# A change to a kernel

A Trainium2 kernel in raw Bass. Each change is traced through the code before it is run; then its result is given, and at the end why.

## The kernel

This version passes the check below. Parts that the changes do not touch are left out, as marked.

~~~python
from contextlib import ExitStack
import math
import concourse.bass as bass
from concourse import mybir
P = 128
D = 256
KC = D // P
B, S = 2, 2048
T = B * S
TT = T // P
G4 = 4
NCH = TT // G4
CW = G4 * P
# ... lines 14 to 23 left out
NB = 2048
# ... lines 25 to 39 left out
K_S = 1024.0
GRAM_S = 64.0
# ... lines 42 to 46 left out
def build(nc, a, out):
    with ExitStack() as ctx:
# ... lines 49 to 79 left out
        xT = [f16(reg_x, h * 4096, 4096).rearrange("p (k t) -> p k t", k=KC) for h in range(2)]
# ... lines 81 to 95 left out
        gram = [sb(f"gram{h}", [P, KC, D], F16) for h in range(2)]
# ... lines 97 to 135 left out
        att = reg_w[:, 0:1024].rearrange("p (r c) -> p r c", c=CW)
        ah = f16(reg_w, 1024, 1024).rearrange("p (r c) -> p r c", c=CW)
        al = f16(reg_w, 2048, 1024).rearrange("p (r c) -> p r c", c=CW)
# ... lines 139 to 145 left out
        sx_sg = kb1[:, 0:2048].bitcast(F32).rearrange("p (r c) -> p r c", c=CW)
        cross_h = kb1[:, 2048:4096].rearrange("p (b t e) -> p b t e", b=4, e=E)
        sx_t1 = reg_v[:, 0:1024].rearrange("p (r c) -> p r c", c=CW)
        sx_hh = reg_v[:, 1024:2048].rearrange("p (r c) -> p r c", c=CW)
        sx_hT = [f16(reg_v, 2048 + h * 1024, 1024).rearrange("p (r e c) -> p r e c", r=2, c=CW) for h in range(2)]
# ... lines 151 to 189 left out
        sums = ctx.enter_context(nc.psum_tensor("sums", [P, 4 * 512], F32))
        bank = ([ctx.enter_context(nc.psum_tensor(f"bank{i}", [P, 512], F32)) for i in range(4)] +
                [sums[:, i * 512:(i + 1) * 512] for i in range(4)])
        s_bank, a_bank = bank[:4], bank[4:]
# ... lines 194 to 204 left out
        KN = NB // P // 2
        kn = [[f16(reg_x, h * 4096 + k * 2048, 1024).rearrange("p (n d) -> p n d", d=D) for k in range(KC)]
# ... lines 207 to 221 left out
        def first_step(c):
            return isinstance(c, int) and c == 0
# ... lines 224 to 260 left out
        gram_mm, gram_hi, gram_lo = sem("gram_mm"), sem("gram_hi"), sem("gram_lo")
        tn_step, tn_sum, tn_dma, tn_made = sem("tn_step"), sem("tn_sum"), sem("tn_dma"), sem("tn_made")
        jobs = []
        def job(need, blocks, hi, lo, scale):
            jobs.append((need, blocks, hi, lo, scale))
        def blk(x3, t, k):
            return x3[:, t, k * P:(k + 1) * P]
        for n, w in enumerate((st_wq, st_wk)):
# ... lines 269 to 287 left out
        EX_AT = {4 + 2 * n: n for n in range(EX_JOBS)}
# ... lines 289 to 295 left out
        late_k = [[kbT[h][:, q * KN + 4 * n:q * KN + 4 * n + 4, :, :].rearrange("p n k c -> p (n k) c")
                   for n in range(2)] for h in (1, 0) for q in range(KC)]
        late = [to for c in range(S // CW) for to in [late_w[c]] + late_k[c]]
# ... lines 299 to 301 left out
        LATE_AT = {S // P * c + LATE_STEPS[n]: LATE_PER * c + n for c in range(S // CW) for n in range(LATE_PER)}
# ... lines 303 to 306 left out
        def w_bank(n):
            return a_bank[n % 3]
# ... lines 309 to 319 left out
        pj = {n: sem(f"pj_{n}") for n in ("mm", "mv", "ve", "rs", "nmr", "qkn", "vhi", "vlo", "tr", "qhi", "qlo")}
# ... lines 321 to 349 left out
        vb_hi, vb_lo = sem("vb_hi"), sem("vb_lo")
# ... lines 351 to 354 left out
        class Mix:
            def __init__(self, nch, nt, stat, mov, pass1, second, pass2, func, scale, bias, split):
                self.nch, self.nt = nch, nt
                self.side = bias is not None
# ... lines 359 to 373 left out
            def s_ps(self, j):
                if not self.side:
# ... lines 376 to 385 left out
        THREE = ((0, 0), (1, 0), (0, 1))
        at_mix = [Mix(S // CW, S // P,
                      lambda part, k, j: qkT[part][:, KC + k, j * P:(j + 1) * P],
                      lambda part, k, c: qkT[part][:, k, bass.ds(c * CW, CW)],
                      THREE, lambda part, j: vp[part][:, j, :], THREE,
                      ACT.Sigmoid, 1.0 / (X_S * X_S * math.sqrt(D)), lambda j: nlogs[:, 0:1], ATT_S)
                  for b in range(B)]
        ff_mix = Mix(NCH, FF // P,
                     lambda part, k, j: w1T[:, j, k, :],
                     lambda part, k, c: xT[part][:, k, bass.ds(c * CW, CW)],
                     ((0, 0), (0, 1)), lambda part, j: w2T[:, j, :], ((0, 0), (1, 0)),
                     ACT.Gelu, 1.0 / X_S, lambda j: b1c[:, j:j + 1], GE_S)
        bk_mix = Mix(NCH, NB // P,
                     lambda part, k, j: kbT[part][:, j, k, :],
                     lambda part, k, c: qsT[part][:, k, bass.ds(c * CW, CW)],
                     THREE, lambda part, j: vb[part][:, j, :], THREE,
                     ACT.Gelu, 1.0 / (QS_S * K_S), None, GE_S)
        bk_b2, bk_tanh, bk_silu = sem("bk_b2"), sem("bk_tanh"), sem("bk_silu")
        block = ctx.enter_context(nc.Block())
        end_x = [(ln["lo"], at(2 * NCH - 1)), (w_lo, WP_SLOT)]
        end_ex = [(ex["lo"], at(EX_JOBS - 1)), (ex["hi"], at(EX_JOBS - 1))]
        end_pj = [[(pj[n], at((b + 1) * (S // P) - 1)) for n in ("qlo", "vlo")] for b in range(B)]
        end_sc = [(q, 16 * TT) for q in xr_st]
        end_sh = [(shx["ev"], at(SX - 1)), (shx["lo"], at(SX - 1)), (rt_done, 1), (w_lo, W_SLOTS)]
        end_rt = [(rt_done, 2)]
        end_mo = [(rex["ev"], at(NSLOT_T // 2 - 1))] + [(q, 16 * (NSLOT_T // 4) + 16) for q in rex_st]
        end_late = [(tn_made, 2), (kn_step, 3 * KC)]
        VB_N = NB // P // NCH
# ... lines 414 to 419 stand in the diff
        @block.sync
        def _(sp):
            def load(dst, src, name, **how):
                sp.dma_start(dst, src, **how).then_inc(ld[name], 16)
            for q in shx_st + rex_st + cb_st + [q for m in mx_st for q in m]:
                sp.sem_inc(q, 16)
            def load_x_all(c):
                sp.dma_start(x_all[:, c, :, :], x_c[c]).then_inc(x_ld[c], 16)
            load_x_all(0)
            load_x_all(1)
            load(st_rw, a["L0_ffn_router_weight"], "rw")
            load_x_all(2)
            load(st_wq, rows(a["L0_attn_Wq"]), "qk")
            load(st_wk, rows(a["L0_attn_Wk"]), "qk")
            load(st_wo, rows(a["L0_attn_Wo"]), "o_v")
            load(st_wv, rows(a["L0_attn_Wv"]), "o_v")
            load(bvf[:, :], a["L0_attn_bv"].rearrange("(t p) -> p t", p=P), "vb", allow_slow_non_contiguous=True)
            load_x_all(3)
# ... lines 438 to 449 left out
            for n, name in enumerate(("L0_attn_bq", "L0_attn_bk")):
# ... lines 451 to 473 left out
            def load_xr(c, i, g, more):
                if not first_step(g):
# ... lines 476 to 502 left out
            def late_piece(n):
                if n < 8:
                    load(st_k[:, 2 * n:2 * n + 2, :], rows(a["L1_attn_k"])[:, 2 * n:2 * n + 2, :], "bank")
                elif n < 12:
                    r = slice(2 * (n - 8), 2 * (n - 8) + 2)
# ... lines 508 to 587 left out
            final = store_mix(bk_mix, out_c, 0, lambda i: fbuf[i])
            def out_halves(c, i):
                for h in range(2):
                    sp.wait_ge(bk_mix.evac_done, at(bk_mix.ch(c)) + h)
                    sp.dma_start(out_c[c][:, 2 * h:2 * h + 2, :], fbuf[i][:, 2 * h:2 * h + 2, :]
                                 ).then_inc(bk_mix.stored[i], 16)
# ... lines 594 to 601 left out
            sp.wait_ge(bk_mix.stored[0], bk_mix.st(NCH // 2))
            sp.wait_ge(bk_mix.stored[1], bk_mix.st(NCH // 2) + 16)
        @block.gpsimd
        def _(pool):
# ... lines 606 to 635 left out
            def bias_row(b):
                pool.wait_ge(rt_mm, NCH)
                pool.wait_ge(shx["gu"], at(SX // B * (b + 1) - 1))
                for h in range(2):
                    pool.memset(xT[h][0:1, 0, b * S:(b + 1) * S], 0.0 if h else X_S).then_inc(ones_row, 1)
# ... lines 641 to 666 left out
            def second_round():
                gate(pool, end_mix(at_mix[0]))
                pool.wait_ge(ld["bank"], 16 * 8)
                for k in range(KC):
                    src = st_k[:, k * KN:(k + 1) * KN, :]
                    pool.tensor_scalar(kn[0][k], src, K_S, None, ALU.mult).then_inc(kn_step, 1)
                    pool.wait_ge(kn_step, 3 * k + 1)
                    pool.tensor_scalar(src, src, K_S, None, ALU.mult).then_inc(kn_step, 1)
                    pool.wait_ge(kn_step, 3 * k + 2)
                    pool.tensor_tensor(kn[1][k], src, kn[0][k], ALU.subtract).then_inc(kn_step, 1)
# ... lines 677 to 696 left out
            for b in range(B):
# ... lines 698 to 701 left out
                def qk_rows(c, i, g, more):
# ... lines 703 to 714 left out
                    elif b == 1 and c < YR * TOPK:
# ... lines 716 to 749 left out
        def _(pe):
# ... lines 751 to 754 left out
            def turn_weights(s):
# ... lines 756 to 761 left out
                elif s < WP_SLOT:
                    need, blocks = jobs[s - 1][0:2]
# ... lines 764 to 767 left out
                    for n, b in enumerate(blocks):
                        mm = pe.transpose(w_bank(s)[:, n * P:(n + 1) * P], b, ident[:, :])
                else:
                    pe.wait_ge(w_lo, WO_SLOT + 1)
                    pe.wait_ge(nat_lo, 1)
                    for k in range(KC):
                        for n, (m, (x, y)) in enumerate([(m, p) for m in range(KC) for p in THREE]):
# ... lines 775 to 785 left out
            def route(c):
                pe.wait_ge(ln["lo"], at(2 * c + 1))
                pe.wait_ge(w_lo, RW + 1)
                for m in range(G4):
                    for n, (k, (x, y)) in enumerate([(k, p) for k in range(KC) for p in THREE]):
                        mm = pe.matmul(a_bank[3][:, bass.ds((c * G4 + m) * E, E)],
                                       xT[x][:, k, bass.ds(c * CW + m * P, P)], rwT[y][:, k, :],
# ... lines 793 to 804 left out
            def counts():
                pe.wait_ge(rt_sel, 1)
                pe.wait_ge(w_lo, W_SLOTS)
                for k in range(4):
                    mm = pe.matmul(a_bank[3][:, k:k + 1], sel_h[:, k * P:(k + 1) * P], ones_h[:, 0:1],
                                   start=True, stop=True)
                mm.then_inc(rt_cnt, 1)
                pe.matmul(a_bank[2][:, :], before_h[:, :], sel_h[:, :], start=True, stop=False)
            def counts_ahead():
                pe.wait_ge(rt_col, 1)
                pe.wait_ge(cross_made, 4)
                for k in range(4):
                    pe.matmul(a_bank[3][:, E:2 * E], cnt_cols[:, k, :], same_eh[:, :], start=(k == 0), stop=(k == 3))
                for k in range(4):
                    mm = pe.matmul(a_bank[2][:, :], cnt_cols[:, k, :],
                                   cross_h[:, k, :, :].rearrange("p t e -> p (t e)"), start=False, stop=(k == 3))
                mm.then_inc(rt_cnt, 1)
            def project(b, t, i):
# ... lines 823 to 826 left out
                for n, (k, (x, y)) in enumerate([(k, p) for k in range(KC) for p in THREE]):
                    mm = pe.matmul(s_bank[i % 4][:, :], xT[x][:, k, bass.ds(b * S + t * P, P)], wqkT[y][:, k, :],
                                   start=(n == 0), stop=(n == 5))
                pe.wait_ge(pj["vlo"], at(first_t + t - 2))
                v_ps = a_bank[2 + i % 2][:, 0:D]
                for n, (k, (x, y)) in enumerate([(k, p) for k in range(KC) for p in THREE]):
                    mm = pe.matmul(v_ps, xT[x][:, k, bass.ds(b * S + t * P, P)], wpT[y][:, k, :],
# ... lines 834 to 842 left out
            def shared_expert():
                def gate_up(c, e):
                    pe.wait_ge(shx["h"], at(2 * c + e - 2))
                    for half in range(2):
                        for n, (kc, (x, y)) in enumerate([(kc, q) for kc in range(KC) for q in THREE]):
                            mm = pe.matmul(s_bank[2 * e + half][:, :], gu[x][:, E + e, kc, half * IM:(half + 1) * IM],
                                           xT[y][:, kc, c * CW:(c + 1) * CW], start=(n == 0), stop=(n == 5))
                    mm.then_inc(shx["gu"], 1)
                def down(c):
                    pe.wait_ge(shx["lo"], at(2 * c + 1))
                    for h in range(2):
                        pe.wait_ge(shx["ev"], at(2 * (c - 1) + h))
                        for q in (2 * h, 2 * h + 1):
                            for n, (e, (x, y)) in enumerate([(e, q2) for e in range(2) for q2 in THREE]):
                                mm = pe.matmul(a_bank[h][:, (q % 2) * D:(q % 2 + 1) * D],
# ... lines 858 to 884 left out
            def routed_experts():
# ... lines 886 to 892 left out
                def gate_up(c, i, es):
                    pe.wait_ge(rex["xl"], at(c))
                    pe.wait_ge(rex["h"], at(c - 2))
                    for m in range(2):
                        for n, (kc, (x, y)) in enumerate([(kc, q) for kc in range(KC) for q in THREE]):
# ... lines 898 to 901 left out
                def down(c, i, es):
                    pe.wait_ge(rex["lo"], at(c))
                    pe.wait_ge(rex["ev"], at(c - 2))
                    for m in range(2):
                        for n, (x, y) in enumerate(THREE):
                            mm = pe.matmul(a_bank[i][:, m * D:(m + 1) * D], ex_buf[3][x][:, i, m * P:(m + 1) * P],
# ... lines 908 to 929 left out
            def split_expert(k):
                if k in EX_AT:
                    need, blocks, _ = ex_job(EX_AT[k])
                    pe.wait_ge(ld[need], 32)
                    pe.wait_ge(ex["lo"], at(EX_AT[k] - 1))
                    for n, w in enumerate(blocks):
                        mm = pe.transpose(bank[3][:, n * P:(n + 1) * P], w, ident[:, :])
                    mm.then_inc(ex["turned"], 1)
            def beside_first(k):
                split_expert(k)
                if k == S // CW * (S // P) - 2:
                    pe.wait_ge(mx_act, at(at_mix[0].step(S // CW - 1, S // P - 2)))
# ... lines 942 to 952 left out
            def first(m, c, j, tile_ready=None, chunk_ready=None, cols=None):
                k = m.step(c, j)
                s_ps, back = m.s_ps(j)
                if first_step(c) and tile_ready:
                    tile_ready(j)
                if chunk_ready and j == 0:
                    chunk_ready(c)
                pe.wait_ge(m.act_done, at(k - back))
                seq = [(kc, q) for kc in range(KC) for q in m.pass1]
                for n, (kc, (x, y)) in enumerate(seq):
                    mm = pe.matmul(s_ps[:, :], m.stat(x, kc, j), m.mov(y, kc, c if cols is None else cols),
                                   start=(n == 0), stop=(n == len(seq) - 1))
                mm.then_inc(m.first_done, 1)
            def attention_loop(m, tile_ready, rows_ready, beside):
                def second(c, j):
                    k = m.step(c, j)
                    pe.wait_ge(m.lo_done, at(k))
                    rows_ready(j)
                    if j == 0:
                        pe.wait_ge(m.evac_read, at(m.ch(c - 2)))
                    for q in range(G4):
                        for n, (x, y) in enumerate(m.pass2):
                            mm = pe.matmul(sums[:, bass.ds((c & 1) * (2 * 512) + q * D, D)],
# ... lines 976 to 978 left out
                                           skip_group_check=True)
                    mm.then_inc(m.second_done, 1)
                with pe.Fori(0, m.nch) as c:
                    for j in range(m.nt):
                        if j + 2 < m.nt:
                            tile_ready(j + 2)
                            first(m, c, j + 2)
                        else:
                            with pe.If_lt(pe.to_reg(c), m.nch - 1):
                                first(m, c + 1, j + 2 - m.nt, cols=(c + 1) & (m.nch - 1))
                        second(c, j)
                        beside(c, j)
            def mix(m, at_step=None, tile_ready=None, rows_ready=None, chunk_ready=None, sums_free=None, side=None,
                    head=2, ahead=None):
                def second(c, i, j):
                    k = m.step(c, j)
                    pe.wait_ge(m.lo_done, at(k))
                    if first_step(c) and rows_ready:
                        rows_ready(j)
                    if j == 0:
                        pe.wait_ge(m.evac_read, at(m.ch(c - 2)))
                        if sums_free:
                            sums_free(c)
                    for q in range(G4):
                        for n, (x, y) in enumerate(m.pass2):
                            part = (ah, al)[x]
                            mm = pe.matmul(a_bank[2 * i + q // 2][:, (q % 2) * D:(q % 2 + 1) * D],
                                           part[:, j % 4, q * P:(q + 1) * P], m.second(y, j),
                                           start=(j == 0 and n == 0 and q % 2 == 0),
                                           stop=(j == m.nt - 1 and n == len(m.pass2) - 1 and q % 2 == 1),
                                           skip_group_check=True)
                        if q == 1 and m is bk_mix and isinstance(c, int) and c == NCH - 1 and j == m.nt - 1:
                            mm.then_inc(m.second_done, 1)
                    mm.then_inc(m.second_done, 1)
                def chunk(c, i, g, more):
                    for j in range(m.nt):
                        if j + 2 < m.nt:
                            first(m, c, j + 2, tile_ready, chunk_ready)
                        elif more or i == 0:
                            first(m, c + 1, j + 2 - m.nt, tile_ready, chunk_ready)
                        elif ahead:
                            ahead(j + 2 - m.nt)
                        second(c, i, j)
                        if at_step:
                            at_step(m.nt * c + j)
                        if side:
                            side(c, i, j)
                by(pe, m.nch, 2, chunk, head=head)
# ... lines 1027 to 1029 left out
            for b in range(B):
# ... lines 1031 to 1034 left out
                def tile_ready(j):
# ... lines 1036 to 1039 left out
                def rows_ready(j):
# ... lines 1041 to 1043 left out
                def turn_qk(t, i, g, more):
                    if more or i == 0:
                        project(b, t + 3, i + 3)
                    if not more and i >= 2:
                        first(at_mix[b], 0, i - 2, tile_ready)
# ... lines 1049 to 1057 left out
                if b == 0:
                    mix(at_mix[b], beside_first, tile_ready, rows_ready)
                else:
                    attention_loop(at_mix[b], tile_ready, rows_ready, turn_late)
                before = end_mix(at_mix[b])
                if b == 0:
                    pe.wait_ge(mx_act, at(at_mix[0].step(S // CW - 1, S // P - 1)))
                    gate(pe, end_ex)
                    routed_experts()
                    before = []
            pe.wait_ge(mx_evac, at(at_mix[1].ch(S // CW - 2)))
            def rows_turned(c):
                pe.wait_ge(q4["l1"], at(2 * c + 1))
            def turn_x(c, b, ps):
                pe.wait_ge(q4["xn"], at(c))
                for m in range(2):
                    for k in range(KC):
                        mm = pe.transpose(ps[:, k * D + m * P:k * D + (m + 1) * P],
                                          xn_rows(c)[:, 2 * b + m, k * P:(k + 1) * P], ident[:, :])
                mm.then_inc(q4["t1"], 1)
            def turn_queries(c, b, ps):
                pe.wait_ge(q4["qs"], at(c))
                for m in range(2):
                    for k in range(KC):
                        mm = pe.transpose(ps[:, k * D + m * P:k * D + (m + 1) * P],
                                          qs[:, 2 * b + m, k * P:(k + 1) * P], ident[:, :])
# ... lines 1084 to 1090 stand in the diff
                if j in (0, 2) and c + 1 < NCH and not (first_step(c) and j == 0):
                    if j:
                        pe.wait_ge(q4["l1"], at(2 * (c + 1)))
                    else:
                        pe.wait_ge(q4["l1"] if c < 2 else q4["l2"], at(1 if c < 2 else 2 * (c - 2) + 1))
                    turn_x(c + 1, j // 2, s_bank[3])
                if j in (4, 6) and c:
                    if j == 6:
                        pe.wait_ge(q4["l2"], at(2 * (c - 1)))
                    elif c + 1 < NCH:
                        pe.wait_ge(q4["l1"], at(2 * (c + 1) + 1))
                    else:
                        pe.wait_ge(q4["l2"], at(2 * (c - 2) + 1))
                    turn_queries(c - 1, j // 2 - 2, s_bank[3])
                gram_products(c, i, j)
            def gram_products(c, i, j):
                if not 2 <= j < 2 + G4:
                    return
# ... lines 1109 to 1119 stand in the diff
                pe.wait_ge(q4["l2"], at(2 * c + 1))
            def fourth_free(j):
                if j == 3:
                    pe.wait_ge(q4["l2"], at(2 * (NCH - 2) + 1))
            def open_bank(j):
                pe.wait_ge(mx_act, at(ff_mix.step(NCH - 1, FF // P - 2)))
# ... lines 1126 to 1132 stand in the diff
            def beside_bank(c, i, j):
                if first_step(c) and j == 5:
                    pe.wait_ge(mx_read, at(ff_mix.ch(NCH - 1)))
                    for b in range(2):
# ... lines 1137 to 1145 stand in the diff
                gram_part(ps, y, [m for m in range(NB // P) if m % KN < 2], True, False)
            pe.wait_ge(late_out, len(late))
            for b in range(2):
                turn_x(0, b, s_bank[2 + b])
            others = [m for m in range(NB // P) if m % KN >= 2]
            gram_part(cross_ps, 1, others, False, True).then_inc(gram_mm, 1)
# ... lines 1152 to 1160 stand in the diff
            for j in range(2):
                first(ff_mix, 0, j, None, rows_turned)
# ... lines 1163 to 1169 stand in the diff
                  pj["qkn"], pj["vhi"], pj["qhi"], mx_act)
            def copy(out_ap, in_ap, scale, done):
                act.activation(out_ap, in_ap, ACT.Copy, scale=scale).then_inc(done, 1)
            act.wait_ge(consts, 1)
            act.activation(thr[:, 0:1], onesf[:, 0:1], ACT.Identity, bias=nlogs[:, 0:1], scale=nlogs[:, 0:1])
            def weights_hi(s):
                if s == BIAS_SLOT:
                    act.wait_ge(ld["small"], 16 * 7)
                    copy(wqkT[0][0:1, 0, :], bqk[:, :], WQK_S, w_hi)
                    return
                act.wait_ge(w_turned, s + 1)
                if s == RW:
                    copy(rwT[0][:, :, :], w_bank(s)[:, 0:2 * E].rearrange("p (k c) -> p k c", k=KC), WQK_S, w_hi)
                elif s == WP_SLOT:
                    copy(wpT[0][:, :, :], w_ps(s), WP_S / (WQK_S * WO_S), w_hi)
                else:
                    copy(jobs[s - 1][2], w_ps(s), jobs[s - 1][4], w_hi)
                if s == WV_AT:
                    act.wait_ge(less_first, 4)
                    copy(wv[0][:, :, :], st_wv, WQK_S, nat_hi)
            def hi_of(c, i, b, banks, dst, scale, turned, done):
                act.wait_ge(turned, at(2 * c + b))
                copy(dst[0][:, :, bass.ds(c * CW + b * D, D)], banks[b][:, :].rearrange("p (k c) -> p k c", k=KC),
# ... lines 1193 to 1210 left out
            for c in range(NCH):
# ... lines 1212 to 1214 left out
                for b in range(2):
                    hi_of(c, i, b, s_bank[2 * i:2 * i + 2], xT, X_S, ln["mm"], ln["hi"])
# ... lines 1217 to 1220 left out
            act.activation(scores[:, :], a_bank[3][:, :], ACT.Sigmoid, scale=1.0 / QK_PS).then_inc(rt_sig, 1)
# ... lines 1222 to 1228 left out
            def inner_hi(expert, c, i):
# ... lines 1230 to 1232 left out
                copy(hT[0][:, i, :], h_bank[i][:, 0:D], 1.0, m["hi"])
            def shared_expert():
# ... lines 1235 to 1239 left out
                def product_hi(c, e):
                    act.wait_ge(shx["h"], at(2 * c + e))
                    act.wait_ge(shx["dn"], at(2 * (c - 2) + 1))
                    copy(sx_hT[0][:, c % 2, e, :], sx_hh[:, e, :], 1.0, shx["hi"])
                def rows_out(c, h):
                    act.wait_ge(shx["dn"], at(2 * c + h))
                    act.wait_ge(shx_st[h], 16 * c + 16)
                    copy(sres[h], a_bank[h][:, :].rearrange("p (m d) -> p m d", m=2), 1.0 / (H_S * WQK_S), shx["ev"])
# ... lines 1248 to 1266 left out
            def values_hi(b, t, i):
                act.wait_ge(pj["mm"], at(b * (S // P) + t))
                copy(vp[0][:, bass.ds(t, 1), :].rearrange("p o e -> p (o e)"), a_bank[2 + i % 2][:, 0:D],
                     V_S / VP_PS, pj["vhi"])
            def routed_experts():
                def rows_hi(c, i):
                    act.wait_ge(rex["xt"], at(c))
                    act.wait_ge(rex["gu"], at(c - 2))
                    copy(xgT[0][:, i, :, :], s_bank[2 + i][:, :].rearrange("p (k c) -> p k c", k=KC), X_S, rex["xh"])
                def rows_out(c, i, g):
                    act.wait_ge(rex["dn"], at(c))
                    act.wait_ge(rex_st[i % 2], 32 * g + 16 * (i // 2) + 16)
                    copy(yres[:, i % 2, :, :], a_bank[i % 2][:, :].rearrange("p (m d) -> p m d", m=2),
                         1.0 / (H_S * WQK_S), rex["ev"])
                def step(c, i, g, more):
# ... lines 1282 to 1286 left out
                    if not first_step(c):
# ... lines 1288 to 1291 left out
                store_rows(0, S // CW - 1, 1)
# ... lines 1293 to 1299 left out
            def expert_hi(c, j):
                n = EX_AT.get(S // P * c + j - 3)
                if n is not None:
                    act.wait_ge(ex["turned"], at(n))
                    copy(ex_job(n)[2][0], side_ps, WQK_S, ex["hi"])
# ... lines 1305 to 1309 left out
            def sigmoid_step(c, j):
                if j % 2 == 0 and not (first_step(c) and j < 4):
                    experts_sigmoid(c * (S // P // 2) + j // 2 - 2, j // 2 % 2)
            def store_rows(b, c, i):
                act.wait_ge(mx_evac, at(at_mix[b].ch(c)))
                act.dma_start(one(s0_c, b * (S // CW) + c), at_rows[b][i]).then_inc(at_mix[b].stored[i], 16)
# ... lines 1316 to 1321 left out
            def mix(m, at_chunk=None, store=None, at_step=None, side=None):
                def chunk(c, i, g, more):
                    for j in range(m.nt):
                        if j == 6 and at_chunk:
                            at_chunk(c, i, g)
                        if j == 6 and store is not None and not first_step(c):
                            store_rows(store, c - 1, 1 - i)
                        if at_step:
                            at_step(c, j)
                        if m is ff_mix or not first_step(c) or j >= 2:
                            attend(m, c, j)
                        if side:
                            side(c, j)
                by(act, m.nch, 2, chunk, head=m.nch - 2 if m is ff_mix else 2)
                if at_step:
                    for j in range(2 if store == 1 else 4):
                        at_step(m.nch, j)
            shared_expert()
            before = end_sh
            for b in range(B):
# ... lines 1342 to 1352 left out
                def rows_hi(t, i, g, more):
# ... lines 1354 to 1359 left out
                    if b == 0 and first_step(t):
                        act.wait_ge(rt_done, 2)
                    act.wait_ge(pj["tr"], at(first_t + t))
                    copy(qkT[0][:, :, bass.ds(t * P, P)],
# ... lines 1364 to 1371 left out
                mix(at_mix[b], store=b, at_step=sigmoid_step if b == 1 else expert_hi,
                    side=late_copy if b == 1 else None)
# ... lines 1374 to 1387 left out
            def half_cols(c, b):
                return slice(c * CW + b * D, c * CW + (b + 1) * D)
            def rows_hi(c, b, ps):
                act.wait_ge(q4["t1"], at(2 * c + b))
                copy(xT[0][:, :, half_cols(c, b)], ps[:, :].rearrange("p (k c) -> p k c", k=KC), 1.0, q4["h1"])
# ... lines 1393 to 1399 left out
            def queries_hi(c, b, ps):
                act.wait_ge(q4["t2"], at(2 * c + b))
                copy(qsT[0][:, :, half_cols(c, b)], ps[:, :].rearrange("p (k c) -> p k c", k=KC), 1.0, q4["h2"])
            def bank_hi(c):
                act.wait_ge(ld["vb"], 32)
                copy(vb[0][:, c * VB_N:(c + 1) * VB_N, :], st_vb[:, c * VB_N:(c + 1) * VB_N, :], K_S, vb_hi)
            def ff_rows(c):
                i = c % 2
                act.wait_ge(mx_second, at(ff_mix.step(c, FF // P - 1)))
                act.wait_ge(ff_mix.stored[i], ff_mix.st(c // 2))
                for h in range(2):
                    ins = act.activation(ff_out[i][:, 2 * h:2 * h + 2, :],
                                         a_bank[2 * i + h][:, :].rearrange("p (o d) -> p o d", o=2), ACT.Copy,
                                         scale=1.0 / GE_S)
                ins.then_inc(mx_read, 1)
                act.wait_ge(mx_read, at(ff_mix.ch(c)))
                act.sem_inc(mx_evac, 1)
            def side(c, j):
                if j == 0 and c > 1:
                    queries_hi(c - 2, 1, s_bank[3])
                elif j == 1 and c:
                    ff_rows(c - 1)
                elif j in (2, 4) and c + 1 < NCH:
# ... lines 1423 to 1430 stand in the diff
                    norm_x1(c + 2)
            act.wait_ge(at_mix[1].stored[0], at_mix[1].st(S // CW // 2))
            norm_x1(0)
            store_rows(1, S // CW - 1, 1)
            for b in range(2):
                rows_hi(0, b, s_bank[2 + b])
            norm_x1(1)
            sigmoid_step(S // CW, 2)
            act.activation(ident_m[:, :], ident[:, :], ACT.Copy, scale=MIX_S)
            act.wait_ge(gram_mm, 1)
# ... lines 1441 to 1447 stand in the diff
            attend(bk_mix, 0, 1)
# ... lines 1449 to 1454 stand in the diff
                act.wait_ge(bk_b2, at(c))
                act.wait_ge(bk_silu, at(c - 2))
                act.activation(tbuf[i], gl[i], ACT.Tanh, scale=0.5).then_inc(bk_tanh, 1)
            mix(bk_mix, tanh_half, side=last_queries_hi)
        @block.vector
        def _(dve):
            dve.memset(onesf[:, :], 1.0)
            dve.memset(nlogs[:, :], -math.log(S)).then_inc(consts, 1)
            open_(dve, ex["lo"], *(ln[n] for n in ("mv", "nmr", "lo")),
                  *(pj[n] for n in ("mv", "ve", "nmr", "vlo", "qlo")),
                  shx["t1"], shx["h"], *(rex[n] for n in ("t1", "h", "lo")), rex["xl"], cb_step, cb_done,
                  *(q4[n] for n in ("x1", "mv", "ve", "nmr", "l1", "nn", "l2")), bk_b2, bk_silu,
                  mx_hi, mx_lo, mx_read, mx_evac)
            def low(out_ap, in_ap, scale, hi_ap, done=None):
                ins = dve.scalar_tensor_tensor(out=out_ap, in0=in_ap, scalar=scale, in1=hi_ap, op0=ALU.mult,
                                               op1=ALU.subtract)
                if done is not None:
                    ins.then_inc(done, 1)
# ... lines 1473 to 1480 left out
            def weights_lo(s):
                dve.wait_ge(w_hi, s + 1)
                if s == RW:
                    low(rwT[1][:, :, :], w_bank(s)[:, 0:2 * E].rearrange("p (k c) -> p k c", k=KC), WQK_S,
                        rwT[0][:, :, :], w_lo)
                elif s < WP_SLOT:
                    low(jobs[s - 1][3], w_ps(s), jobs[s - 1][4], jobs[s - 1][2], w_lo)
                elif s == WP_SLOT:
                    low(wpT[1][:, :, :], w_ps(s), WP_S / (WQK_S * WO_S), wpT[0][:, :, :], w_lo)
                else:
                    low(wqkT[1][0:1, 0, :], bqk[:, :], WQK_S, wqkT[0][0:1, 0, :], w_lo)
                if s == WV_AT:
                    dve.wait_ge(nat_hi, 1)
                    low(wv[1][:, :, :], st_wv, WQK_S, wv[0][:, :, :], nat_lo)
# ... lines 1495 to 1520 left out
            def low_of(c, i, b, banks, dst, scale, his, done):
                dve.wait_ge(his, at(2 * c + b))
                cols = bass.ds(c * CW + b * D, D)
                low(dst[1][:, :, cols], banks[b][:, :].rearrange("p (k c) -> p k c", k=KC), scale,
                    dst[0][:, :, cols], done)
# ... lines 1526 to 1537 left out
            for c in range(NCH):
                i = c % 2
                for b in range(2):
                    low_of(c, i, b, s_bank[2 * i:2 * i + 2], xT, X_S, ln["hi"], ln["lo"])
# ... lines 1542 to 1563 left out
            def routing():
# ... lines 1565 to 1605 left out
                dve.tensor_copy(cnt_cols, spread(a_bank[3][:, 0:4].rearrange("p (b o) -> p b o", o=1), 2, P)
# ... lines 1607 to 1620 left out
                total = a_bank[3][:, E:2 * E]
# ... lines 1622 to 1634 left out
                ins = dve.tensor_tensor(cnt, a_bank[2][:, :].rearrange("p (t e) -> p t e", e=E),
# ... lines 1636 to 1659 left out
            def inner(expert, c, i):
                m, (sg, t1, hh, hT), h_bank = expert
                ps = s_bank[i][:, :].rearrange("p (e c) -> p e c", e=2)
                t3 = t1[:, i, :].rearrange("p (e c) -> p e c", e=2)
                dve.wait_ge(m["sig"], at(c))
                dve.tensor_tensor(t3, sg[:, i, :].rearrange("p (e c) -> p e c", e=2), ps[:, :, 0:IM], ALU.mult
# ... lines 1666 to 1668 left out
                dve.scalar_tensor_tensor(out=hh[:, i, :].rearrange("p (e c) -> p e c", e=2), in0=t3,
                                         scalar=H_S / (QK_PS * QK_PS), in1=ps[:, :, IM:2 * IM],
                                         op0=ALU.mult, op1=ALU.mult).then_inc(m["h"], 1)
            def inner_lo(expert, c, i):
                m, (sg, t1, hh, hT), h_bank = expert
                dve.wait_ge(m["hi"], at(c))
                low(hT[1][:, i, :], h_bank[i][:, 0:D], 1.0, hT[0][:, i, :], m["lo"])
# ... lines 1676 to 1693 left out
            def slot_rows_lo(c, i):
                dve.wait_ge(rex["xh"], at(c))
                low(xgT[1][:, i, :, :], s_bank[2 + i][:, :].rearrange("p (k c) -> p k c", k=KC), X_S,
# ... lines 1697 to 1729 left out
            def combine(c, j):
# ... lines 1731 to 1734 left out
                if not first_step(t):
# ... lines 1736 to 1747 left out
            def split_step(m, c, j):
# ... lines 1749 to 1754 left out
                low(al[:, j % 4, :], att[:, j % 2, :], m.split, ah[:, j % 4, :], m.lo_done)
            def mix(m, evac, at_chunk=None, at_step=None, ahead_of_last=None, side=None, bias=None):
                def split(c, j):
                    split_step(m, c, j)
                def chunk(c, i, g, more):
                    for j in range(2, m.nt):
                        if j == 3 and bias:
                            bias(c, i, g)
                        if j == 7 and at_chunk:
                            at_chunk(c, i, g)
                        split(c, j)
                        if at_step:
                            at_step(c, j)
                        if side:
                            side(c, j)
                    if more or i == 0:
                        for j in range(2):
                            split(c + 1, j)
                            if at_step:
                                at_step(c + 1, j)
                            if side:
                                side(c + 1, j)
                    if ahead_of_last and not more and i == 1:
                        ahead_of_last()
                    if evac:
                        dve.wait_ge(m.second_done, at(m.step(c, m.nt - 1)))
                        dve.wait_ge(m.stored[i], m.st(g))
                        evac(m, c, i)
                for j in range(2):
                    if m is ff_mix:
                        split(0, j)
                        side(0, j)
                    if at_step:
                        at_step(0, j)
                by(dve, m.nch, 2, chunk, head=m.nch - 2 if m is ff_mix else 2 if side or at_step is expert_lo else 0)
# ... lines 1790 to 1797 left out
            def expert_lo(c, j):
                k = S // P * c + j
                n = EX_AT.get(k - 2)
                if n is not None:
                    hi, lo = ex_job(n)[2]
                    dve.wait_ge(ex["hi"], at(n))
                    low(lo, side_ps, WQK_S, hi, ex["lo"])
# ... lines 1805 to 1810 left out
            def half(h, i):
                return a_bank[2 * i + h][:, :].rearrange("p (o d) -> p o d", o=2)
# ... lines 1813 to 1824 left out
            def add_up(c, ms=range(G4)):
# ... lines 1826 to 1828 left out
                rows_ = slice(ms[0], ms[-1] + 1)
# ... lines 1830 to 1857 left out
            def combine_and_first_rows(c, j):
                if isinstance(c, int) and S // P * c + j == S // CW * (S // P) - 1:
                    return
                combine(c, j)
                if isinstance(c, int) and S // P * c + j in ROWS_AT:
# ... lines 1863 to 1866 left out
                    elif n == 18:
# ... lines 1868 to 1873 left out
            for b in range(B):
# ... lines 1875 to 1881 left out
                def row_moments(t, i):
# ... lines 1883 to 1887 left out
                    low(vp[1][:, rows_t, :].rearrange("p o e -> p (o e)"), a_bank[2 + i % 2][:, 0:D], V_S / VP_PS,
# ... lines 1889 to 1894 left out
                def rows_lo(t, i, g, more):
# ... lines 1896 to 1902 left out
                    cols = bass.ds(t * P, P)
                    low(qkT[1][:, :, cols], qk_ps(i, more)[:, :].rearrange("p (k c) -> p k c", k=2 * KC), X_S,
                        qkT[0][:, :, cols], pj["qlo"])
# ... lines 1906 to 1914 left out
                if b == 0:
                    mix(at_mix[b], evac_attention, at_step=expert_lo, ahead_of_last=first_slot)
                else:
                    mix(at_mix[b], evac_attention, at_step=combine_and_first_rows, ahead_of_last=second_moments)
# ... lines 1919 to 1922 left out
            def rows_lo2(c, b, ps):
                cols = slice(c * CW + b * D, c * CW + (b + 1) * D)
                dve.wait_ge(q4["h1"], at(2 * c + b))
                low(xT[1][:, :, cols], ps[:, :].rearrange("p (k c) -> p k c", k=KC), 1.0, xT[0][:, :, cols], q4["l1"])
            def queries_lo(c, b, ps):
                cols = slice(c * CW + b * D, c * CW + (b + 1) * D)
                dve.wait_ge(q4["h2"], at(2 * c + b))
                low(qsT[1][:, :, cols], ps[:, :].rearrange("p (k c) -> p k c", k=KC), 1.0, qsT[0][:, :, cols],
                    q4["l2"])
            def norms(c, b):
# ... lines 1933 to 1935 left out
                for m in (2 * b, 2 * b + 1):
                    ins = dve.tensor_tensor_reduce(out=junk[m % 2], in0=a_bank[2 * (1 - i) + b][:, (m % 2) * D:(m % 2 + 1) * D],
                                                   in1=xn_rows(c)[:, m, :], scale=1.0 / (QS_S * QS_S * GRAM_S * NB),
# ... lines 1939 to 1941 left out
            def bank_lo(c):
                dve.wait_ge(vb_hi, at(c))
                low(vb[1][:, c * VB_N:(c + 1) * VB_N, :], st_vb[:, c * VB_N:(c + 1) * VB_N, :], K_S,
                    vb[0][:, c * VB_N:(c + 1) * VB_N, :], vb_lo)
            def side(c, j):
                if j == 0 and c > 1:
                    queries_lo(c - 2, 1, s_bank[3])
                if j in (2, 4) and c + 1 < NCH:
                    rows_lo2(c + 1, j // 2 - 1, s_bank[3])
                if j == 6 and c:
                    queries_lo(c - 1, 0, s_bank[3])
                if c + 2 < NCH:
                    if j == 0:
                        add_up(c + 2)
                    elif j in (1, 3):
                        row_stats(c + 2, range(j - 1, j + 1))
                    elif j == 4:
                        row_moments2(c + 2)
                    elif j == 6:
                        if first_step(c):
                            for i in range(2):
                                dve.wait_ge(cb_st[i], 16 * (TT // 2) + 16)
# ... lines 1964 to 1983 stand in the diff
                dve.wait_ge(bk_ld[i], X0 + 32 * g + 32)
                dve.tensor_tensor(gl[i], gl[i], spread(b2_b[:, :].rearrange("p (o d) -> p o d", o=1), 1, G4), ALU.add
                                  ).then_inc(bk_b2, 1)
            def silu2(c, i, g):
                dve.wait_ge(bk_tanh, at(c))
                dve.scalar_tensor_tensor(out=gl[i], in0=tbuf[i], scalar=1.0, in1=gl[i], op0=ALU.add, op1=ALU.mult
                                         ).then_inc(bk_silu, 1)
            def evac_bank(m, c, i):
                dve.wait_ge(bk_silu, at(c))
                if isinstance(c, int) and c == NCH - 1:
                    for h in range(2):
                        m2 = slice(2 * h, 2 * h + 2)
                        dve.wait_ge(m.second_done, at(m.step(c, m.nt - 1)) + h)
                        dve.scalar_tensor_tensor(out=gl[i][:, m2, :], in0=half(h, i), scalar=0.5 / (GE_S * K_S),
                                                 in1=gl[i][:, m2, :], op0=ALU.mult, op1=ALU.mult
                                                 ).then_inc(m.evac_read, 1)
                        dve.wait_ge(m.evac_read, at(m.ch(c)) + h)
                        dve.tensor_tensor(fbuf[i][:, m2, :], gl[i][:, m2, :], xl[i][:, m2, :], ALU.add
                                          ).then_inc(m.evac_done, 1)
                    return
                for h in range(2):
                    ins = dve.scalar_tensor_tensor(out=gl[i][:, 2 * h:2 * h + 2, :], in0=half(h, i),
                                                   scalar=0.5 / (GE_S * K_S), in1=gl[i][:, 2 * h:2 * h + 2, :],
# ... lines 2007 to 2010 left out
            mix(bk_mix, evac_bank, silu2, side=last_queries_lo, bias=add_bias2)
# ... lines 2012 to 2030 left out
~~~

## The check

Each version is built for the chip and then run in the instruction-level simulator with its race detector on. The run must end, and the outputs must be finite and agree with the reference within bounds. A version can fail by a data race, a semaphore race, a deadlock, NaN or inf, wrong values, a read of memory that it has not written, or a refusal by the build. The simulator fills memory that was never written with NaN and refuses most reads of bytes that still belong to an earlier tile.

## Change 1, to the kernel above

~~~diff
--- before.py
+++ after.py
@@ -414,6 +414,10 @@
         def qk_ps(i, more):
             return s_bank[3] if i == 3 and not more else a_bank[i % 2]
         gram_ps, cross_ps = (sums[:, n * 512:(n + 1) * 512].rearrange("p (k c) -> p k c", k=KC) for n in range(2))
+        gram_cols = [slice(0, P), slice(0, D)]
+        def blocks(r, off_diagonal):
+            b = r.rearrange("p k (n c) -> p (k n) c", c=P)
+            return b[:, 2:3, :] if off_diagonal else b[:, 0:4:3, :]
         cross_m, ident_m = wpT[0], before_h
         def end_mix(m):
             return [(m.evac_done, at(m.ch(m.nch - 1)))] + [(q, m.st(m.nch // 2)) for q in m.stored]
@@ -1084,7 +1088,7 @@
                 mm.then_inc(q4["t2"], 1)
             def products_read(c):
                 if c == 0:
-                    pe.wait_ge(gram_lo, 1)
+                    pe.wait_ge(gram_lo, 2)
                 else:
                     pe.wait_ge(q4["nn"], at(2 * (c - 1) + 1))
             def beside_ff(c, i, j):
@@ -1109,11 +1113,12 @@
                 t = j - 2
                 if t == 0:
                     pe.wait_ge(mx_read, at(ff_mix.ch(c - 1)))
-                    pe.wait_ge(gram_lo, 1)
-                for n, (k, (x, y)) in enumerate([(k, p) for k in range(KC) for p in THREE]):
-                    mm = pe.matmul(a_bank[2 * (1 - i) + t // 2][:, (t % 2) * D:(t % 2 + 1) * D],
-                                   xT[x][:, k, c * CW + t * P:c * CW + (t + 1) * P], gram[y][:, k, :],
-                                   start=(n == 0), stop=(n == 5))
+                    pe.wait_ge(gram_lo, 2)
+                for n, (k, (x, y)) in enumerate([(k, p) for k in (1, 0) for p in THREE]):
+                    ps = a_bank[2 * (1 - i) + t // 2][:, (t % 2) * D:(t % 2 + 1) * D]
+                    mm = pe.matmul(ps[:, gram_cols[k]], xT[x][:, k, c * CW + t * P:c * CW + (t + 1) * P],
+                                   gram[y][:, k, gram_cols[k]], start=(n == 0), stop=(n == 5),
+                                   skip_group_check=True)
                 if t % 2:
                     mm.then_inc(q4["gm"], 1)
             def queries_ready(c):
@@ -1126,7 +1131,6 @@
                 first(bk_mix, 0, j, fourth_free, queries_ready)
             def bank_sums_free(c):
                 if first_step(c):
-                    pe.wait_ge(vb_lo, NCH)
                     pe.wait_ge(q4["nn"], at(2 * NCH - 1))
                 elif isinstance(c, int) and c == 1:
                     pe.wait_ge(q4["l2"], at(2 * NCH - 1))
@@ -1137,9 +1141,10 @@
                         turn_queries(NCH - 1, b, a_bank[2 + b])
             def gram_part(ps, y, row_tiles, begin, end):
                 for k in range(KC):
+                    cols = slice(0, D) if y else gram_cols[k]
                     for n, m in enumerate(row_tiles):
-                        mm = pe.matmul(ps[:, k, :], kn[0][m // KN][:, m % KN, k * P:(k + 1) * P],
-                                       kn[y][m // KN][:, m % KN, :], start=(begin and k == 0 and n == 0),
+                        mm = pe.matmul(ps[:, k, cols], kn[0][m // KN][:, m % KN, k * P:(k + 1) * P],
+                                       kn[y][m // KN][:, m % KN, cols], start=(begin and k == 0 and n == 0),
                                        stop=(end and k == KC - 1 and n == len(row_tiles) - 1), skip_group_check=True)
                 return mm
             for y, ps in ((1, cross_ps), (0, gram_ps)):
@@ -1152,9 +1157,9 @@
             gram_part(gram_ps, 0, others, False, False)
             pe.wait_ge(gram_hi, 1)
             for k in range(KC):
-                pe.matmul(gram_ps[:, k, :], ident_m[:, :], cross_m[:, k, :], start=False, stop=False,
-                          skip_group_check=True)
-                for n in range(KC):
+                pe.matmul(gram_ps[:, k, gram_cols[k]], ident_m[:, :], cross_m[:, k, gram_cols[k]], start=False,
+                          stop=False, skip_group_check=True)
+                for n in range(k + 1):
                     mm = pe.matmul(gram_ps[:, k, n * P:(n + 1) * P], cross_m[:, n, k * P:(k + 1) * P], ident_m[:, :],
                                    start=False, stop=(k == KC - 1 and n == KC - 1), skip_group_check=True)
             mm.then_inc(gram_mm, 1)
@@ -1163,7 +1168,9 @@
             turn_x(1, 0, s_bank[3])
             mix(ff_mix, chunk_ready=rows_turned, sums_free=products_read, side=beside_ff, head=NCH - 2,
                 ahead=open_bank)
-            mix(bk_mix, tile_ready=fourth_free, chunk_ready=queries_ready, sums_free=bank_sums_free, side=beside_bank)
+            def values_ready(j):
+                pe.wait_ge(vb_lo, j // VB_N + 1)
+            mix(bk_mix, tile_ready=fourth_free, rows_ready=values_ready, chunk_ready=queries_ready, sums_free=bank_sums_free, side=beside_bank)
         @block.scalar
         def _(act):
             open_(act, ln["xn"], ln["hi"], ex["hi"], *(m[n] for m in (shx, rex) for n in ("sig", "hi", "ev")), rex["xh"], cb_sig, q4["xn"], vb_hi, q4["h1"], q4["qs"], q4["h2"], bk_tanh,
@@ -1423,8 +1430,8 @@
                     rows_hi(c + 1, j // 2 - 1, s_bank[3])
                 elif j == 3 and c:
                     scale_queries(c - 1)
-                elif j == 5:
-                    bank_hi(c)
+                elif j == 5 and c >= NCH - 2:
+                    bank_hi(c - (NCH - 2))
                 elif j == 6 and c:
                     queries_hi(c - 1, 0, s_bank[3])
                 elif j == 7 and c + 2 < NCH:
@@ -1441,7 +1448,8 @@
             copy(cross_m[:, :, :], cross_ps, 1.0 / MIX_S, gram_hi)
             act.activation(thr[:, 0:1], onesf[:, 0:1], ACT.Gelu)
             act.wait_ge(gram_mm, 2)
-            copy(gram[0][:, :, :], gram_ps, GRAM_S / (K_S * K_S), gram_hi)
+            for off in (False, True):
+                copy(blocks(gram[0][:, :, :], off), blocks(gram_ps, off), (1 + off) * GRAM_S / (K_S * K_S), gram_hi)
             mix(ff_mix, side=side)
             attend(bk_mix, 0, 0)
             queries_hi(NCH - 2, 1, s_bank[3])
@@ -1449,6 +1457,8 @@
             scale_queries(NCH - 1)
             ff_rows(NCH - 1)
             def last_queries_hi(c, j):
+                if first_step(c) and j < NCH - 2:
+                    bank_hi(j + 2)
                 if first_step(c) and j in (9, 10):
                     queries_hi(NCH - 1, j - 9, a_bank[j - 7])
             def tanh_half(c, i, g):
@@ -1964,20 +1974,24 @@
                         shifts(c + 2, c % 2, q4)
                 if j in (5, 7):
                     norms(c, j // 2 - 2)
-                if j == 7:
-                    bank_lo(c)
+                if j == 7 and c >= NCH - 2:
+                    bank_lo(c - (NCH - 2))
             shifts(1, 1, q4)
             combine(S // CW - 1, S // P - 1)
             for b in range(2):
                 rows_lo2(0, b, s_bank[2 + b])
             experts_silu(TT - 1, (TT - 1) % 2)
-            dve.wait_ge(gram_hi, 2)
-            low(gram[1][:, :, :], gram_ps, GRAM_S / (K_S * K_S), gram[0][:, :, :], gram_lo)
+            for off in (False, True):
+                dve.wait_ge(gram_hi, 2 + off)
+                low(blocks(gram[1][:, :, :], off), blocks(gram_ps, off), (1 + off) * GRAM_S / (K_S * K_S),
+                    blocks(gram[0][:, :, :], off), gram_lo)
             mix(ff_mix, None, side=side)
             split_step(bk_mix, 0, 0)
             queries_lo(NCH - 2, 1, s_bank[3])
             split_step(bk_mix, 0, 1)
             def last_queries_lo(c, j):
+                if first_step(c) and 2 <= j < NCH:
+                    bank_lo(j)
                 if first_step(c) and j in (10, 11):
                     queries_lo(NCH - 1, j - 10, a_bank[j - 8])
             def add_bias2(c, i, g):
~~~

### Trace

1. Hunks in order.
- `gram_cols` (k=0: columns 0:128, k=1: columns 0:256) and `blocks`. With `(k n)` giving 4 blocks, `0:4:3` picks blocks 0 and 3, and `2:3` picks block 2 (k=1, n=0).
- `products_read(0)`: the `gram_lo` wait goes from 1 to 2.
- `gram_products`: `gram_lo` 2, k order (1, 0), output and moving operand cut to `gram_cols[k]` in `a_bank`.
- `bank_sums_free`: the wait `vb_lo >= NCH` is removed.
- `gram_part`: `gram_ps` (a_bank[0]) loses block 1; `cross_ps` (a_bank[1]) stays whole.
- The identity matmuls are cut, `n in range(k + 1)`.
- `values_ready(j)` waits on `vb_lo` per tile.
- ACT: `bank_hi` moves to ff chunks 6 and 7 and bank chunk 0; `gram[0]` is copied in two instructions, each raising `gram_hi`.
- DVE: `bank_lo` moves likewise; `gram[1]` is written in two steps, each raising `gram_lo`.

2. Numbers. T=4096, TT=32, NCH=8, NB/P=16, VB_N=2, KC=2. A gram row is 512 fp32, one 2 KiB bank. The definition of `at` is left out; its uses (`act.wait_ge(pj["mm"], at(...))`) read as "item n done".

3. Writers of `gram_ps`. The first matmul has `start=True` at k=0, n=0, columns 0:128 of 128 partitions. The Trainium skill, page "PSUM — Partial Sum Buffer", states that this clears the written-bits of the whole bank and that a later matmul without the flag overwrites where the bit is clear. So k=1, columns 0:256, overwrites at its first tile and then adds. Identity step: k=0 writes columns 0:128 and block n=0; k=1 writes 0:256 and blocks n=0, 1. `stop` at k=1, n=1 is still reached, and `mm.then_inc(gram_mm, 1)` sits on it. Block 1 is never written in this group.

4. Is block 1 read? `blocks` reads 0, 3, then 2, on ACT and on DVE. `gram[y][:, 0, 0:128]` is block 0 and `gram[y][:, 1, 0:256]` is blocks 2 and 3. All three are written for y=0 by the copies and for y=1 by `low`. Block 1 of `gram[h]` stays unwritten, and the printed lines show no other reader. The strided view steps 384 elements inside a 512-element row, so it stays in the partition and in the bank.

5. Values. Full form: x·G·xᵀ = x0G00x0 + x0G01x1 + x1G10x0 + x1G11x1, with G symmetric (hi·hi plus cross plus its transpose). The new product gives columns 0:128 = x1·2G10 + x0·G00 and columns 128:256 = x1·G11. Its dot with `xn_rows(c)` in `norms` is the same sum. Block 2's transposed term is `cross_m[:, 0, 128:256]` as stationary operand, which is C01ᵀ, and `cross_m` is still copied whole. Flags: n=0 is k=1 with `start=True` over all 256 columns; k=0 (n=3..5) adds into 0:128. The second t of a bank clears bits only after the first t's six matmuls, and data stays. The doubled fp16 block holds off-diagonal entries; the diagonal is about 64·2048 times the mean square of k, the off-diagonal entries being sums of mixed sign and smaller, so doubling them adds no overflow. The arithmetic holds.

6. The two copies and two lows on bank a_bank[0]. ACT after `gram_mm >= 2`: copy A (diagonal, `gram_hi` 1→2), copy B (block 2, 2→3). The earlier `cross_m` copy gave 1. DVE: `wait_ge(gram_hi, 2)`, low A reads blocks 0 and 3 of `gram_ps`; `wait_ge(gram_hi, 3)`, low B. Question: does low A overlap copy B? Low A waits only for copy A. Copy B follows copy A directly on ACT with no wait on `gram_lo`. No line orders low A against copy B. Both read PSUM `sums[:, 0:512]`, all 128 partitions, columns 0:128 and 384:512 against 256:384.

7. Is read against read a fault here? The same PSUM page states that two different engines on one bank and quadrant collide, a ScalarE read with a VectorE read included, and whether or not the columns are disjoint; it says to guard by bank, not by address. In the old code, `gram_hi >= 2` came after ACT's only read of `gram_ps`, so the two readers were in series. That series is now broken. In SBUF the pair is clean: copy B writes `gram[0]` block 2, low A reads blocks 0 and 3. If DVE stands at its wait already, low A starts just as copy B starts. The pair is unordered on every schedule.

8. Semaphore counts. `gram_hi`: all increments come from ACT, whose queue is strict FIFO by that page; PE's wait for 1 cannot be met by copies A or B, which need `gram_mm >= 2`, raised after that wait. `gram_lo` reaches 2 after both lows. PE's first write to a_bank[0] in ff chunk 0 passes `products_read(0)`, so it follows both lows and, through `gram_hi >= 3`, both copies. Closed.

9. `vb` schedule. ACT: `bank_hi(0)` at ff c=6, j=5; `bank_hi(1)` at c=7; `bank_hi(2..7)` after `attend(bk,0,j)` for j=0..5 (j=0, 1 run `side` without `attend`). Eight increments, in order. DVE: `bank_lo(0)`, `bank_lo(1)` at j=7 of c=6, 7; bank chunk 0 loops j=2..15 and runs `bank_lo(j)` for j=2..7 after `split(0,j)`. `side(c + 1, j)` has c+1=1 and does nothing. PE `second(0,j)` needs `vb_lo >= j//2+1`: j=0 needs 1, j=4 needs 3 (`bank_lo(2)`), j=15 needs 8 (`bank_lo(7)`). Tile j lies in group j//2, so each read is covered, the hi part through `vb_hi`.

10. A cycle? `bank_lo(j)` waits on `bank_hi(j)`, issued after `attend(0,j-2)`, which needs `first(0,j-2)`; that is issued on PE before `second(0,j-4)`. `second(0,2j)`, the first user of group j, comes later than all of these for j≥2. No cycle appears. The lines of `attend` and `by` are left out; the head chunk is taken as an integer, as the existing `first_step(c)` tests beside it require. In ff, `head=m.nch - 2` leaves chunks 6 and 7; `c >= NCH - 2` and `c * VB_N` slices need integers there, as `c + 2 < NCH` and the old `bank_hi(c)` slices do.

11. Lifetime of `st_vb`. It is now read into bank chunk 0. Its placement, and whether `gl`, `xl`, `tbuf`, `fbuf` or `qsT` share its bytes, is in lines left out, so nothing is concluded.

12. Weighing. Values, written-bits, coverage and counts close. The printed lines show one fault: DVE's low A and ACT's copy B read bank a_bank[0] with nothing between them, before the ff mix starts and so ahead of any `st_vb` matter. The doubt is whether the detector reports a read-read pair on one bank. The forecast is a PSUM bank conflict reported as a data race.

Verdict before the run: it fails with a data race (chance of passing: 40 in 100).

### Result

The version failed with a data race.

~~~text
PsumBankConflict: PSUM bank conflict (core 0): DVE READ(sums) and the earlier Activation READ(sums) both use PSUM bank 0, partitions 0-31, and nothing orders them: the earlier instruction is Activation instruction #743 and engine DVE is only synchronized with Activation instructions through #742.
Prior Instruction I-13412 : ACT Activation out=[dt.float16@gram0_set+256:[[512, 128], [1, 128]]] in=[dt.float32@sums_set+256:[[2048, 128], [1, 128]], 0, 0.0001220703125, 0] func=ActivationFunctionType.Copy  update:S[gram_hi]++1
Current Instruction I-16782 : DVE TensorScalarPtr wait:S[gram_hi]>=2 out=[dt.float16@gram1_set:[[512, 128], [384, 2], [1, 128]]] in=[dt.float32@sums_set:[[2048, 128], [384, 2], [1, 128]], 0.00006103515625, dt.float16@gram0_set:[[512, 128], [384, 2], [1, 128]]] op0=AluOpType.mult reverse0=False op1=AluOpType.subtract reverse1=False apply_transpose=False is_tensor_scalar_addr=False is_scalar_tensor_tensor=True is_tensor_tensor_scan=False negate_second_output=False  update:S[gram_lo]++1
~~~

## Trying a fix

Steps 6 and 7 found it. Activation #743, `sums_set+256`, is copy B; the DVE instruction is low A, whose `S[gram_hi]>=2` synchronizes it only through #742, copy A. A repair must make both lows wait for `gram_hi` 3, the last ACT read of bank 0.

~~~diff
--- before.py
+++ after.py
@@ -1982,6 +1982,6 @@
                 rows_lo2(0, b, s_bank[2 + b])
             experts_silu(TT - 1, (TT - 1) % 2)
+            dve.wait_ge(gram_hi, 3)
             for off in (False, True):
-                dve.wait_ge(gram_hi, 2 + off)
                 low(blocks(gram[1][:, :, :], off), blocks(gram_ps, off), (1 + off) * GRAM_S / (K_S * K_S),
                     blocks(gram[0][:, :, :], off), gram_lo)
~~~

`gram_hi` rises three times, all on ACT and without any wait on `gram_lo`, so a wait for 3 is met and follows both copies. Both lows then read bank 0 alone, and PE's waits for `gram_lo` 2 keep its writes behind them. No cycle is added. The remaining risk is the delayed reading of `st_vb` in bank chunk 0: its bytes may be shared by a buffer placed in left-out lines. That risk is moderate, so a pass is more likely than not. Chance of passing: 77 in 100.

The patched version passed the check.

The run confirms that waiting for `gram_hi` 3 removes the conflict, and that nothing the check sees stood behind it; the patched version was not run on a chip. The patch cures the fault and gives up only the overlap of low A with copy B, which one bank forbids. "A repair must make both lows wait for `gram_hi` 3" is too strict: with the old waits kept on DVE, ACT could instead wait for `gram_lo` 1 before copy B, which puts low A ahead of it. "the last ACT read of bank 0" is too wide: `ff_rows` later reads `a_bank[0]`. No hunk was tested alone.

## Why change 1 failed

The deciding rule is in the Trainium skill, page "PSUM — Partial Sum Buffer": two engines on one bank and quadrant collide, read against read included, even on disjoint columns. Before the change, `gram_hi >= 2` followed ACT's single read of `gram_ps`.

By that page, an overlap on a chip raises `PSUM_COLLISION` and colliding readers mostly get wrong data, which here could corrupt `gram[0]` or `gram[1]` (not run on a chip).

The trace in hindsight. Steps 6 and 7 decided it, and they hold. The message settles step 12's doubt: the detector reports a read-read pair on one bank.

Steps 10 and 11 rested on left-out lines (`attend`, `by`, the placement of `st_vb`), and step 5's overflow argument rested on input sizes that are not printed. The patched version passed, which closes these doubts for the simulator and the checked inputs only. The trace named no second fault, and the run showed none.

To carry over. When one ScalarE read of a PSUM bank is split into several and a VectorE reader of the same bank waits on its semaphore, check that each split read is ordered against that reader, not only the piece whose data it needs: the reader's wait counts the last of them, or ScalarE waits for the reader before its next piece. The same holds for any two different engines among TensorE, ScalarE and VectorE on one bank and quadrant, reads and writes alike; disjoint columns do not keep them apart.
